# A change to a kernel

A Trainium2 kernel in Tile for eight cores. Each change is traced through the code before it is run; then its result is given, and at the end why.

## The inputs

The reference program's inputs, by name, type and shape, before any split over the cores:

~~~text
L0_attn_a_x: bfloat16 [8, 512, 256]
L0_attn_a_W_q: bfloat16 [256, 256]
L0_attn_a_W_k: bfloat16 [256, 256]
L0_attn_a_W_v: bfloat16 [256, 256]
L0_attn_b_q_w: bfloat16 [16, 64, 256]
L0_attn_b_q_b: bfloat16 [16, 1, 64]
L0_attn_b_k_w: bfloat16 [16, 64, 256]
L0_attn_b_k_b: bfloat16 [16, 1, 64]
L0_attn_b_v_w: bfloat16 [16, 64, 256]
L0_attn_b_v_b: bfloat16 [16, 1, 64]
L0_attn_b_l_w: bfloat16 [256, 1024]
L0_attn_b_l_b: bfloat16 [1, 256]
L0_ffn_W_r: bfloat16 [256, 256]
L0_ffn_W_k: bfloat16 [256, 256]
L0_ffn_W_v: bfloat16 [256, 256]
L0_ffn_mu_r: bfloat16 [256]
L0_ffn_mu_k: bfloat16 [256]
~~~

## The kernel

This version passes the check below.

~~~python
from contextlib import ExitStack
from concourse import bass, mybir
from concourse.masks import make_identity
from concourse.replica_groups import get_dma_mask_from_physical, logical_to_physical_core_id
BF = mybir.dt.bfloat16
F32 = mybir.dt.float32
AF = mybir.ActivationFunctionType
OP = mybir.AluOpType
AX = mybir.AxisListType
ET = mybir.EngineType
CORES = ("core_a", "core_b", "hbm")
L_MAX = 1e20
def input_shard_spec():
    return {"L0_attn_a_x": (CORES, None, None)}
def kernel(tc, ins, outs):
    nc = tc.nc
    out = outs[0]
    x_in = ins["L0_attn_a_x"]
    with tc.sbuf_pool(name="const", bufs=1) as cst, tc.sbuf_pool(name="rot", bufs=3) as rot, \
            tc.psum_pool(name="ps", bufs=1) as ps, tc.sbuf_pool(name="attn", bufs=2) as at, \
            tc.manual_schedule(engines={ET.PE, ET.Activation, ET.DVE, ET.Pool}):
        def bank(shape, dtype, name):
            return ps.tile(shape, dtype, name=name, tag="s", bufs=5)
        def bank2(shape, dtype, name):
            return ps.tile(shape, dtype, name=name, tag="pp", bufs=2)
        pid = nc.sync.partition_id()
        x_sb = cst.tile([128, 4, 256], BF, name="x_sb")
        xr = x_in[0].rearrange("(t p) d -> p t d", p=128)
        nc.sync.dma_start(out=x_sb[:, 0:2, :], in_=xr[:, 0:2, :])
        nc.scalar.dma_start(out=x_sb[:, 2:4, :], in_=xr[:, 2:4, :])
        nat = {}
        def load_nat(key, eng):
            t = cst.tile([128, 2, 256], BF, name="nat_" + key)
            eng.dma_start(out=t[:], in_=ins["L0_attn_a_W_" + key].rearrange("(c p) d -> p c d", p=128))
            nat[key] = t
        load_nat("k", nc.sync)
        load_nat("v", nc.scalar)
        load_nat("q", nc.sync)
        small = cst.tile([20, 128], BF, name="small")
        nc.sync.dma_start(out=small[16:18, :], in_=ins["L0_ffn_mu_r"].rearrange("(c p) -> c p", p=128))
        nc.sync.dma_start(out=small[18:20, :], in_=ins["L0_ffn_mu_k"].rearrange("(c p) -> c p", p=128))
        nc.sync.dma_start(out=small[0:8, :], in_=ins["L0_attn_b_q_b"].rearrange("(c h) o p -> c (h o p)", h=2))
        nc.sync.dma_start(out=small[8:16, :], in_=ins["L0_attn_b_k_b"].rearrange("(c h) o p -> c (h o p)", h=2))
        raw = {}
        for key in ("k", "r", "v"):
            raw[key] = cst.tile([128, 2, 256], BF, name="raw_" + key)
            for dc in range(2):
                nc.sync.dma_start(out=raw[key][:, dc, :], in_=ins["L0_ffn_W_" + key][:, dc * 128 : dc * 128 + 128], transpose=True)
        WB = {k: cst.tile([128, 2, 1024], BF, name="wb_" + k) for k in ("q", "k", "v")}
        for w in ("q", "k", "v"):
            for dc in range(2):
                src = ins["L0_attn_b_%s_w" % w].rearrange("h p d -> (h p) d")
                nc.sync.dma_start(out=WB[w][:, dc, :], in_=src[:, dc * 128 : dc * 128 + 128], transpose=True)
        vb_bc = cst.tile([128, 1024], BF, name="vb_bc")
        lb_bc = cst.tile([128, 256], BF, name="lb_bc")
        nc.sync.dma_start(out=lb_bc[:], in_=ins["L0_attn_b_l_b"].rearrange("o n -> (o n)").partition_broadcast(128))
        nc.sync.dma_start(out=vb_bc[:], in_=ins["L0_attn_b_v_b"].rearrange("h o p -> (o h p)").partition_broadcast(128))
        LWT = cst.tile([128, 9, 256], BF, name="lwt")
        for c in range(8):
            nc.sync.dma_start(out=LWT[:, c + 1, :], in_=ins["L0_attn_b_l_w"][:, c * 128 : c * 128 + 128], transpose=True)
        warm = cst.tile([128, 1], F32, name="warm")
        nhalf = cst.tile([128, 8], F32, name="nhalf")
        nc.vector.memset(nhalf[:], -0.5)
        nc.scalar.activation(out=warm[:], in_=nhalf[:, 0:1], func=AF.Exp)
        zeros = cst.tile([128, 512], BF, name="zeros")
        nc.vector.memset(zeros[:], 0.0)
        ident = cst.tile([128, 128], BF, name="ident")
        make_identity(nc, ident[:])
        accs = [ps.tile([128, 2, 256], F32, name="acc0")]
        idle = bank([128, 512], F32, "idle")
        def acc(t):
            return accs[t // 2][:, t % 2, :]
        def keep_warm(n):
            for _ in range(n):
                nc.tensor.matmul(idle[:], lhsT=zeros[:, 0:128], rhs=zeros[:], start=True, stop=True, skip_group_check=True)
        keep_warm(6)
        ones_c = cst.tile([128, 128], BF, name="ones_c")
        nc.gpsimd.memset(ones_c[:], 1.0 / 512.0)
        every = cst.tile([128, 8, 4, 256], BF, name="every")
        x4 = cst.tile([128, 4, 256], BF, name="x4")
        WT = {k: cst.tile([128, 2, 256], BF, name="wt_" + k) for k in ("q", "k", "v", "fk", "fr", "fv", "fk2", "fr2")}
        smallT = cst.tile([128, 20], F32, name="smallT")
        omu = cst.tile([128, 4], F32, name="omu")
        xT2 = cst.tile([128, 2, 513], BF, name="xT2")
        xT4 = cst.tile([128, 2, 513], BF, name="xT4")
        nc.gpsimd.memset(xT2[:, :, 0:1], 0.0)
        nc.gpsimd.memset(xT4[:, :, 0:1], 0.0)
        class LN:
            def __init__(self, src, xT, off, t0, n, tag):
                self.src, self.xT, self.off, self.t0, self.n, self.tag = src, xT, off, t0, n, "%s%d" % (tag, t0)
                self.st = cst.tile([128, n, 6], F32, name="st" + self.tag)
                self.mv = cst.tile([128, n, 2], F32, name="mv" + self.tag)
                self.rs = cst.tile([128, n], F32, name="rs" + self.tag)
                self.ve = cst.tile([128, n], F32, name="ve" + self.tag)
                self.xn = cst.tile([128, n, 256], BF, name="xn" + self.tag)
                self.pt = {}
            def bn(self, src=None):
                for i in range(self.n):
                    a = src(self.t0 + i) if src else self.src[:, self.t0 + i, :]
                    nc.vector.bn_stats(out=self.st[:, i, :], in_=a)
            def pow(self):
                for i in range(self.n):
                    self.agg(i)
                self.rsqrt()
            def agg(self, i):
                nc.vector.bn_aggr(out=self.mv[:, i, :], in_=self.st[:, i, :])
            def rsqrt(self):
                nc.vector.tensor_scalar(out=self.ve[:], in0=self.mv[:, :, 1], scalar1=1e-5, scalar2=None, op0=OP.add)
                nc.gpsimd.tensor_tensor(out=self.rs[:], in0=self.ve[:], in1=nhalf[:, 0 : self.n], op=OP.pow)
            def norm(self, i=None, src=None):
                for i in range(self.n) if i is None else [i]:
                    nc.vector.tensor_scalar(
                        out=self.xn[:, i, :], in0=src(self.t0 + i) if src else self.src[:, self.t0 + i, :], scalar1=self.mv[:, i, 0:1], scalar2=self.rs[:, i : i + 1],
                        op0=OP.subtract, op1=OP.mult,
                    )
            def tr(self, i, eng):
                pt = bank([128, 2, 128], BF, "pt" + self.tag)
                for dc in range(2):
                    nc.tensor.transpose(pt[:, dc, :], self.xn[:, i, dc * 128 : dc * 128 + 128], ident[:])
                c = self.off + (self.t0 + i) * 128
                if eng == "v":
                    nc.vector.tensor_copy(out=self.xT[:, :, c : c + 128], in_=pt[:])
                else:
                    nc.scalar.copy(out=self.xT[:, :, c : c + 128], in_=pt[:])
        xT1 = cst.tile([128, 2, 512], BF, name="xT1")
        a0, a1 = LN(x_sb, xT1, 0, 0, 2, "1"), LN(x_sb, xT1, 0, 2, 2, "1")
        ve1 = cst.tile([128, 4], F32, name="ve1")
        def center(a):
            a.bn()
            a.agg(0)
            a.agg(1)
            for i in range(2):
                nc.vector.tensor_scalar(out=a.xn[:, i, :], in0=x_sb[:, a.t0 + i, :], scalar1=a.mv[:, i, 0:1], scalar2=None, op0=OP.subtract)
        center(a0)
        center(a1)
        for a in (a0, a1):
            nc.vector.tensor_scalar(out=ve1[:, a.t0 : a.t0 + 2], in0=a.mv[:, :, 1], scalar1=1e-5, scalar2=None, op0=OP.add)
        ptw = {}
        def wtr(key, pool):
            ptw[key] = pool([128, 2, 256], BF, "ptw")
            for ec in range(2):
                for dc in range(2):
                    nc.tensor.transpose(ptw[key][:, dc, ec * 128 : ec * 128 + 128], nat[key][:, ec, dc * 128 : dc * 128 + 128], ident[:])
        wtr("k", bank)
        nc.scalar.copy(out=WT["k"][:], in_=ptw["k"][:])
        a0.tr(0, "s")
        wtr("v", bank2)
        a0.tr(1, "s")
        wtr("q", bank2)
        nc.scalar.copy(out=WT["v"][:], in_=ptw["v"][:])
        ss = cst.tile([128, 2, 4], F32, name="ss")
        ssc = cst.tile([128, 2, 4], F32, name="ssc")
        rn = cst.tile([128, 2, 4], F32, name="rn")
        kv = cst.tile([128, 4, 256], BF, name="kv")
        pg = acc(0)
        PR, PQ = {}, {}
        def a_mm(key, ps=(0, 1)):
            for p in ps:
                two = (bank2 if key == "q" else bank)([128, 2, 256], F32, "p" + key)
                PR[key, p] = two
                for i in range(2):
                    t = 2 * p + i
                    for dc in range(2):
                        nc.tensor.matmul(two[:, i, :], lhsT=xT1[:, dc, t * 128 : t * 128 + 128], rhs=WT[key][:, dc, :], start=dc == 0 and i == 0, stop=dc == 1, skip_group_check=True)
                    PQ[key, t] = two[:, i, :]
        vsb = cst.tile([128, 4, 256], BF, name="vsb")
        def a_sq(j, t):
            junk = rot.tile([128, 256], BF, name="junk")
            nc.scalar.activation(out=junk[:], in_=PQ["kq"[j], t], func=AF.Square, accum_out=ss[:, j, t : t + 1])
        def a_pow(j, t):
            v, sc = ve1[:, t : t + 2], ssc[:, j, t : t + 2]
            nc.vector.scalar_tensor_tensor(out=sc, in0=v, scalar=1e-24, in1=ss[:, j, t : t + 2], op0=OP.mult, op1=OP.max)
            if j == 0:
                nc.vector.tensor_tensor(out=sc, in0=sc, in1=v, op=OP.mult)
            nc.gpsimd.tensor_tensor(out=rn[:, j, t : t + 2], in0=ssc[:, j, t : t + 2], in1=nhalf[:, 0:2], op=OP.pow)
        def a_kv(t):
            nc.vector.scalar_tensor_tensor(out=kv[:, t, :], in0=PQ["k", t], scalar=rn[:, 0, t : t + 1], in1=vsb[:, t, :], op0=OP.mult, op1=OP.mult)
            nc.tensor.matmul(pg, lhsT=ones_c[:], rhs=kv[:, t, :], start=t == 0, stop=t == 3)
        def fscale(key, dc, eng=None):
            mu = 2 if key[0] == "k" else 0
            sc = omu[:, mu + dc : mu + dc + 1] if len(key) == 2 else smallT[:, 16 + mu + dc : 17 + mu + dc]
            if eng is None:
                nc.scalar.activation(out=WT["f" + key][:, dc, :], in_=raw[key[0]][:, dc, :], func=AF.Copy, scale=sc)
            else:
                eng.tensor_scalar(out=WT["f" + key][:, dc, :], in0=raw[key[0]][:, dc, :], scalar1=sc, scalar2=None, op0=OP.mult)
        a_mm("k", (0,))
        a_sq(0, 0)
        a_sq(0, 1)
        a1.tr(0, "v")
        a1.tr(1, "v")
        nc.vector.tensor_copy(out=WT["q"][:], in_=ptw["q"][:])
        a_pow(0, 0)
        a_mm("k", (1,))
        a_sq(0, 2)
        a_sq(0, 3)
        a_mm("v")
        nc.vector.tensor_copy(out=vsb[:, 0:2, :], in_=PR["v", 0][:])
        nc.scalar.copy(out=vsb[:, 2:4, :], in_=PR["v", 1][:])
        a_pow(0, 2)
        a_mm("q")
        for t in range(4):
            a_sq(1, t)
        keep_warm(3)
        a_kv(0)
        a_kv(1)
        a_pow(1, 0)
        a_kv(2)
        a_kv(3)
        a_pow(1, 2)
        QS = {}
        for t in range(2):
            QS[t] = rot.tile([128, 256], BF, name="qs", bufs=2)
            nc.vector.tensor_scalar(out=QS[t][:], in0=PQ["q", t], scalar1=rn[:, 1, t : t + 1], scalar2=None, op0=OP.mult)
        pts = bank([128, 20], BF, "pts")
        nc.tensor.transpose(pts[:], small[:], ident[0:20, 0:20])
        gf = cst.tile([128, 256], BF, name="gf")
        nc.scalar.copy(out=gf[:], in_=pg)
        qs2 = cst.tile([128, 256], BF, name="qs2")
        nc.scalar.activation(out=qs2[:], in_=PQ["q", 2], func=AF.Copy, scale=rn[:, 1, 2:3])
        nc.scalar.copy(out=smallT[:], in_=pts[:])
        keep_warm(11)
        x1 = cst.tile([128, 4, 256], BF, name="x1")
        b0, b1 = LN(x1, xT2, 1, 0, 2, "2"), LN(x1, xT2, 1, 2, 2, "2")
        QG = {}
        def x1_mul(t):
            QG[t] = rot.tile([128, 256], BF, name="qg", bufs=4)
            if t in QS:
                nc.vector.tensor_tensor(out=QG[t][:], in0=QS[t][:], in1=gf[:], op=OP.mult)
                return
            nc.vector.scalar_tensor_tensor(out=QG[t][:], in0=PQ["q", t], scalar=rn[:, 1, t : t + 1], in1=gf[:], op0=OP.mult, op1=OP.mult)
        def x1_add(t, eng):
            eng.tensor_tensor(out=x1[:, t, :], in0=QG[t][:], in1=x_sb[:, t, :], op=OP.add)
        x1_mul(0)
        x1_mul(1)
        QG[2] = rot.tile([128, 256], BF, name="qg", bufs=4)
        nc.gpsimd.tensor_tensor(out=QG[2][:], in0=qs2[:], in1=gf[:], op=OP.mult)
        nc.gpsimd.tensor_scalar(out=omu[:], in0=smallT[:, 16:20], scalar1=-1.0, scalar2=1.0, op0=OP.mult, op1=OP.add)
        x1_add(2, nc.gpsimd)
        x1_add(0, nc.vector)
        x1_add(1, nc.vector)
        for key in ("k", "k2", "r"):
            for dc in range(2):
                fscale(key, dc)
        b0.bn()
        b0.pow()
        x1_mul(3)
        nc.vector.bn_stats(out=b1.st[:, 0, :], in_=x1[:, 2, :])
        x1_add(3, nc.vector)
        b0.norm()
        nc.vector.bn_stats(out=b1.st[:, 1, :], in_=x1[:, 3, :])
        fscale("r2", 0, nc.gpsimd)
        b1.pow()
        b1.norm()
        class FFN:
            def __init__(self, src, dst, xT, t0, n, tag):
                self.src, self.dst, self.xT, self.t0, self.n, self.tag = src, dst, xT, t0, n, "%s%d" % (tag, t0)
                self.kact = cst.tile([128, 2, n * 128], BF, name="kact" + self.tag)
                self.rl = cst.tile([128, 2, n * 128], BF, name="rl" + self.tag)
                self.th = cst.tile([128, n, 256], BF, name="th" + self.tag)
                self.y = cst.tile([128, n, 256], BF, name="y" + self.tag)
            def k(self):
                c, w_ = self.t0 * 128, self.n * 128
                for e in range(2):
                    pk = bank([128, w_], F32, "pk" + self.tag)
                    n = 0
                    for w, off in (("fk", 1), ("fk2", 0)):
                        for dc in range(2):
                            nc.tensor.matmul(pk[:], lhsT=WT[w][:, dc, e * 128 : e * 128 + 128], rhs=self.xT[:, dc, off + c : off + c + w_], start=n == 0, stop=n == 3)
                            n += 1
                    nc.scalar.activation(out=self.rl[:, e, :], in_=pk[:], func=AF.Relu)
            def sq(self):
                for e in range(2):
                    nc.vector.tensor_tensor(out=self.kact[:, e, :], in0=self.rl[:, e, :], in1=self.rl[:, e, :], op=OP.mult)
            def r(self):
                pr = bank([128, self.n, 256], F32, "pr" + self.tag)
                for i in range(self.n):
                    c = (self.t0 + i) * 128
                    n = 0
                    for w, off in (("fr", 1), ("fr2", 0)):
                        for dc in range(2):
                            nc.tensor.matmul(pr[:, i, :], lhsT=self.xT[:, dc, off + c : off + c + 128], rhs=WT[w][:, dc, :], start=n == 0 and i == 0, stop=n == 3, skip_group_check=True)
                            n += 1
                nc.scalar.activation(out=self.th[:], in_=pr[:], func=AF.Tanh, scale=0.5)
            def o(self):
                self.po = bank2([128, self.n, 256], F32, "po" + self.tag)
                for i in range(self.n):
                    for e in range(2):
                        nc.tensor.matmul(self.po[:, i, :], lhsT=self.kact[:, e, i * 128 : i * 128 + 128], rhs=WT["fv"][:, e, :], start=e == 0 and i == 0, stop=e == 1, skip_group_check=True)
            def sq_act(self):
                nc.scalar.activation(out=self.kact[:], in_=self.rl[:], func=AF.Square)
            def y1(self, i):
                nc.vector.scalar_tensor_tensor(out=self.y[:, i, :], in0=self.th[:, i, :], scalar=1.0, in1=self.po[:, i, :], op0=OP.add, op1=OP.mult)
            def x1(self, i, eng):
                t = self.t0 + i
                eng.tensor_tensor(out=self.dst[:, t, :], in0=self.y[:, i, :], in1=self.src[:, t, :], op=OP.add)
            def fin(self):
                for i in range(self.n):
                    nc.vector.scalar_tensor_tensor(out=self.y[:, i, :], in0=self.th[:, i, :], scalar=1.0, in1=self.po[:, i, :], op0=OP.add, op1=OP.mult)
                for i in range(self.n):
                    t = self.t0 + i
                    nc.vector.tensor_tensor(out=self.dst[:, t, :], in0=self.y[:, i, :], in1=self.src[:, t, :], op=OP.add)
        x2 = cst.tile([128, 4, 256], BF, name="x2")
        f0, f1, f2 = FFN(x1, x2, xT2, 0, 2, "2"), FFN(x1, x2, xT2, 2, 1, "2"), FFN(x1, x2, xT2, 3, 1, "2")
        xT3 = cst.tile([128, 2, 512], BF, name="xT3")
        c0, c1, c2 = LN(x2, xT3, 0, 0, 2, "3"), LN(x2, xT3, 0, 2, 1, "3"), LN(x2, xT3, 0, 3, 1, "3")
        b0.tr(0, "s")
        b0.tr(1, "s")
        fscale("r2", 1)
        nc.scalar.mul(out=WT["fv"][:], in_=raw["v"][:], mul=0.5)
        keep_warm(1)
        f0.k()
        f0.sq()
        b1.tr(0, "s")
        b1.tr(1, "v")
        f0.r()
        f0.o()
        f0.y1(0)
        f0.y1(1)
        f0.x1(0, nc.vector)
        f0.x1(1, nc.vector)
        f1.k()
        f1.sq_act()
        f1.r()
        c0.bn()
        f2.k()
        f1.o()
        f2.sq_act()
        f1.y1(0)
        c0.agg(0)
        f1.x1(0, nc.vector)
        c0.agg(1)
        f2.r()
        c1.bn()
        f2.o()
        f2.y1(0)
        c0.rsqrt()
        c1.agg(0)
        f2.x1(0, nc.vector)
        c1.rsqrt()
        c2.bn()
        c2.pow()
        c0.norm()
        c1.norm()
        c2.norm()
        keep_warm(8)
        c0.tr(0, "s")
        c0.tr(1, "s")
        c1.tr(0, "s")
        c2.tr(0, "v")
        KQ0 = {}
        for w in ("q", "k"):
            KQ0[w] = bank([128, 256], F32, "kq0")
            for dc in range(2):
                nc.tensor.matmul(KQ0[w][:], lhsT=WB[w][:, dc, 0:128], rhs=xT3[:, dc, 0:256], start=dc == 0, stop=dc == 1)
        x3 = cst.tile([128, 4, 256], BF, name="x3")
        vv = cst.tile([128, 8, 4, 128], BF, name="vv")
        x2b = cst.tile([128, 4, 256], BF, name="x2b")
        lr = cst.tile([128, 130], F32, name="lr")
        def lsum(hp):
            return lr[:, hp * 8 : hp * 8 + 8].rearrange("p (k h) -> p k h", h=2)
        def rinv(hp):
            c = 64 if hp == 7 else 74 + hp * 8
            return lr[:, c : c + 8].rearrange("p (k h) -> p k h", h=2)
        QT, KT, E, VS, PC = {}, {}, {}, {}, {}
        CT = cst.tile([128, 9, 512], BF, name="cT")
        def proj(hp, w):
            pp = bank2([128, 512], F32, "pp" + w)
            for dc in range(2):
                nc.tensor.matmul(pp[:], lhsT=WB[w][:, dc, hp * 128 : hp * 128 + 128], rhs=xT3[:, dc, :], start=dc == 0, stop=dc == 1)
            d = at.tile([128, 512], BF, name=w + "T")
            b = hp + (8 if w == "k" else 0)
            nc.vector.tensor_scalar(out=d[:], in0=pp[:], scalar1=smallT[:, b : b + 1], scalar2=None, op0=OP.add)
            (QT if w == "q" else KT)[hp] = d
        def vproj(hp):
            pp = bank2([128, 4, 128], F32, "ppv")
            for t in range(4):
                for dc in range(2):
                    nc.tensor.matmul(pp[:, t, :], lhsT=xT3[:, dc, t * 128 : t * 128 + 128], rhs=WB["v"][:, dc, hp * 128 : hp * 128 + 128], start=dc == 0 and t == 0, stop=dc == 1, skip_group_check=True)
            nc.vector.tensor_tensor(
                out=vv[:, hp], in0=pp[:], in1=vb_bc[:, hp * 128 : hp * 128 + 128].unsqueeze(1).to_broadcast([128, 4, 128]), op=OP.add)
        S = {}
        def scores(g):
            hp, kb = divmod(g, 4)
            for h in range(2):
                s = bank([128, 512], F32, "sc")
                r = slice(h * 64, h * 64 + 64)
                nc.tensor.matmul(s[:], lhsT=KT[hp][r, kb * 128 : kb * 128 + 128], rhs=QT[hp][r, :], start=True, stop=True)
                S[g, h] = s
        def exps(g):
            hp, kb = divmod(g, 4)
            if kb == 0:
                E[hp] = [at.tile([128, 4, 512], BF, name="E%d" % h, bufs=3) for h in range(2)]
                VS[hp] = at.tile([128, 4, 128], BF, name="vs")
            for h in range(2):
                nc.scalar.activation(out=E[hp][h][:, kb, :], in_=S.pop((g, h))[:], func=AF.Exp, scale=0.125, accum_out=lsum(hp)[:, kb, h : h + 1])
        def vscale(hp, kbs):
            k0, k1 = kbs
            nc.vector.reciprocal(out=rinv(hp)[:, k0:k1, :], in_=lsum(hp)[:, k0:k1, :])
            for kb in range(k0, k1):
                nc.gpsimd.tensor_tensor(
                    out=VS[hp][:, kb, :].rearrange("p (h c) -> p h c", h=2),
                    in0=vv[:, hp, kb, :].rearrange("p (h c) -> p h c", h=2),
                    in1=rinv(hp)[:, kb, :].unsqueeze(2).to_broadcast([128, 2, 64]),
                    op=OP.mult,
                )
        def av(hp, kbs):
            if kbs[0] == 0:
                PC[hp] = bank2([128, 512], F32, "pc")
            for kb in range(*kbs):
                for h in range(2):
                    nc.tensor.matmul(PC[hp][h * 64 : h * 64 + 64, :], lhsT=VS[hp][:, kb, h * 64 : h * 64 + 64], rhs=E[hp][h][:, kb, :], start=kb == 0, stop=kb == 3)
        def ctx_evac(hp):
            nc.vector.tensor_copy(out=CT[:, hp + 1, :], in_=PC[hp][:])
        def outp(hp, ts):
            for t in range(*ts):
                nc.tensor.matmul(acc(t), lhsT=CT[:, hp + 1, t * 128 : t * 128 + 128], rhs=LWT[:, hp + 1, :], start=False, stop=hp == 7, skip_group_check=True)
        def first_kq():
            for w, D, b in (("q", QT, 0), ("k", KT, 8)):
                D[0] = at.tile([128, 512], BF, name=w + "T")
                p2 = bank2([128, 256], F32, "kq1")
                for dc in range(2):
                    nc.tensor.matmul(p2[:], lhsT=WB[w][:, dc, 0:128], rhs=xT3[:, dc, 256:512], start=dc == 0, stop=dc == 1)
                nc.scalar.activation(out=D[0][:, 0:256], in_=KQ0[w][:], func=AF.Identity, bias=smallT[:, b : b + 1])
                nc.vector.tensor_scalar(out=D[0][:, 256:512], in0=p2[:], scalar1=smallT[:, b : b + 1], scalar2=None, op0=OP.add)
        first_kq()
        for t in range(4):
            nc.gpsimd.tensor_tensor(out=x2b[:, t, :], in0=x2[:, t, :], in1=lb_bc[:], op=OP.add)
        def residual(p):
            for t in (2 * p, 2 * p + 1):
                nc.tensor.matmul(acc(t), lhsT=ident[:], rhs=x2b[:, t, :], start=t % 2 == 0, stop=False, skip_group_check=True)
        ones_1 = cst.tile([128, 1], F32, name="ones_1")
        nc.gpsimd.memset(ones_1[:], 1.0)
        nc.gpsimd.memset(LWT[:, 0, :], 0.0)
        nc.gpsimd.memset(CT[:, 0, :], 0.0)
        fine = cst.tile([1, 18], F32, name="fine")
        flag = cst.tile([1, 1], mybir.dt.int32, name="flag")
        P7 = []
        def av7(kbs):
            if kbs[0] == 0:
                P7.extend(bank2([128, 256], F32, "pc7") for _ in range(2))
            for kb in range(*kbs):
                for c in range(2):
                    for h in range(2):
                        nc.tensor.matmul(P7[c][h * 64 : h * 64 + 64, :], lhsT=VS[7][:, kb, h * 64 : h * 64 + 64], rhs=E[7][h][:, kb, c * 256 : c * 256 + 256], start=kb == 0, stop=kb == 3)
        pieces = [(t, p, p + 64) for t in range(4) for p in (0, 64)]
        stack = ExitStack()
        scores(0)
        scores(1)
        for hp in range(7):
            g = hp * 4
            if hp >= 1:
                vscale(hp - 1, (0, 4))
            exps(g)
            exps(g + 1)
            proj(hp + 1, "q")
            proj(hp + 1, "k")
            if hp == 1:
                residual(0)
            if hp >= 2:
                outp(hp - 2, (0, 2))
            vproj(hp)
            scores(g + 2)
            scores(g + 3)
            exps(g + 2)
            exps(g + 3)
            if hp >= 1:
                av(hp - 1, (0, 4))
                ctx_evac(hp - 1)
            if hp == 4:
                cc = stack.enter_context(tc.collective(replica_groups=[list(range(8))], shared_outs=[every[:]], sems=len(pieces)))
            scores(g + 4)
            scores(g + 5)
        vscale(6, (0, 4))
        exps(28)
        vproj(7)
        exps(29)
        nc.vector.tensor_reduce(out=lr[:, 72:73], in_=lr[:, 0:56], axis=AX.X, op=OP.add)
        nc.vector.tensor_reduce(out=lr[:, 73:74], in_=lr[:, 74:130], axis=AX.X, op=OP.add)
        outp(5, (0, 2))
        vscale(7, (0, 1))
        scores(30)
        exps(30)
        scores(31)
        av(6, (0, 4))
        ctx_evac(6)
        vscale(7, (1, 2))
        exps(31)
        outp(6, (0, 2))
        av7((0, 2))
        vscale(7, (2, 3))
        cnt = bank([1, 18], F32, "cnt")
        nc.vector.reciprocal(out=rinv(7)[:, 3:4, :], in_=lsum(7)[:, 3:4, :])
        nc.tensor.matmul(cnt[:], lhsT=ones_1[:], rhs=lr[:, 56:74], start=True, stop=True)
        av7((2, 3))
        nc.vector.tensor_tensor(
            out=VS[7][:, 3, :].rearrange("p (h c) -> p h c", h=2),
            in0=vv[:, 7, 3, :].rearrange("p (h c) -> p h c", h=2),
            in1=rinv(7)[:, 3, :].unsqueeze(2).to_broadcast([128, 2, 64]),
            op=OP.mult,
        )
        nc.vector.tensor_scalar(out=fine[:], in0=cnt[:], scalar1=L_MAX, scalar2=0.0, op0=OP.is_le, op1=OP.add, accum_out=flag[:])
        av7((3, 4))
        for c in range(2):
            nc.scalar.copy(out=CT[:, 8, c * 256 : c * 256 + 256], in_=P7[c][:])
        fv = nc.values_load(flag[0:1, 0:1])
        with tc.If(fv < 18, preferred_fallthrough_block=False):
            residual(0)
            fb = {w: cst.tile([128, 512], BF, name="fb_" + w) for w in ("q", "k")}
            fbb = cst.tile([128, 2], F32, name="fbb")
            fe = [cst.tile([128, 4, 512], BF, name="fe%d" % h) for h in range(2)]
            fvs = cst.tile([128, 4, 128], BF, name="fvs")
            fl = cst.tile([128, 4, 2], F32, name="fl")
            fr = cst.tile([128, 4, 2], F32, name="fr")
            mx = cst.tile([128, 1], F32, name="mx")
            nmx = cst.tile([128, 1], F32, name="nmx")
            with tc.For_i(0, 8) as i:
                for t in range(2):
                    nc.tensor.matmul(acc(t), lhsT=CT[:, bass.ds(i, 1), t * 128 : t * 128 + 128].rearrange("p o t -> p (o t)"), rhs=LWT[:, bass.ds(i, 1), :].rearrange("p o d -> p (o d)"), start=False, stop=False, skip_group_check=True)
                for n, w in enumerate(("q", "k")):
                    nc.vector.tensor_copy(out=fbb[:, n : n + 1], in_=smallT[:, bass.ds(i + 8 * n, 1)])
                    pp = bank2([128, 512], F32, "fpp")
                    for dc in range(2):
                        nc.tensor.matmul(pp[:], lhsT=WB[w][:, dc, bass.ds(i * 128, 128)], rhs=xT3[:, dc, :], start=dc == 0, stop=dc == 1)
                    nc.vector.tensor_scalar(out=fb[w][:], in0=pp[:], scalar1=fbb[:, n : n + 1], scalar2=None, op0=OP.add)
                for kb in range(4):
                    for h in range(2):
                        sc = bank([128, 512], F32, "fsc")
                        r = slice(h * 64, h * 64 + 64)
                        nc.tensor.matmul(sc[:], lhsT=fb["k"][r, kb * 128 : kb * 128 + 128], rhs=fb["q"][r, :], start=True, stop=True)
                        nc.vector.tensor_reduce(out=mx[:], in_=sc[:], axis=AX.X, op=OP.max)
                        nc.vector.tensor_scalar(out=nmx[:], in0=mx[:], scalar1=-0.125, scalar2=None, op0=OP.mult)
                        nc.scalar.activation(out=fe[h][:, kb, :], in_=sc[:], func=AF.Exp, scale=0.125, bias=nmx[:], accum_out=fl[:, kb, h : h + 1])
                nc.vector.reciprocal(out=fr[:], in_=fl[:])
                for kb in range(4):
                    nc.vector.tensor_tensor(
                        out=fvs[:, kb, :].rearrange("p (h c) -> p h c", h=2),
                        in0=vv[:, bass.ds(i, 1), kb, :].rearrange("p o (h c) -> p (o h) c", h=2),
                        in1=fr[:, kb, :].unsqueeze(2).to_broadcast([128, 2, 64]),
                        op=OP.mult,
                    )
                pc = bank2([128, 512], F32, "fpc")
                for kb in range(4):
                    for h in range(2):
                        nc.tensor.matmul(pc[h * 64 : h * 64 + 64, :], lhsT=fvs[:, kb, h * 64 : h * 64 + 64], rhs=fe[h][:, kb, :], start=kb == 0, stop=kb == 3)
                nc.vector.tensor_copy(out=CT[:, bass.ds(i + 1, 1), :].rearrange("p o t -> p (o t)"), in_=pc[:])
        outp(7, (0, 2))
        accs.append(bank([128, 2, 256], F32, "acc1"))
        residual(1)
        for hp in range(8):
            outp(hp, (2, 4))
        units = ((0, 1), (1, 1), (2, 1), (3, 1))
        d = [LN(x3, xT4, 1, t0, n, "4") for t0, n in units]
        g = [FFN(x3, x4, xT4, t0, n, "4") for t0, n in units]
        d[0].bn(acc)
        d[0].pow()
        d[1].bn(acc)
        for t in range(2):
            nc.scalar.copy(out=x3[:, t, :], in_=acc(t))
        d[1].pow()
        d[0].norm()
        d[0].tr(0, "s")
        nc.scalar.copy(out=x3[:, 2:4, :], in_=accs[1][:])
        g[0].k()
        d[1].norm()
        d[1].tr(0, "s")
        d[2].bn()
        d[2].pow()
        d[3].bn()
        d[3].pow()
        g[0].sq()
        g[0].r()
        d[2].norm()
        d[3].norm()
        g[0].o()
        g[0].fin()
        g[1].k()
        d[2].tr(0, "s")
        g[1].r()
        g[1].sq()
        g[1].o()
        g[1].fin()
        g[2].k()
        d[3].tr(0, "s")
        g[2].r()
        g[2].sq()
        g[2].o()
        g[2].fin()
        g[3].k()
        g[3].r()
        g[3].sq()
        g[3].o()
        g[3].fin()
        for arm in tc.SwitchCoreId([ET.Pool], n=128):
            rank = arm.logical % 8
            base = arm.logical - rank
            here = arm.pa.phys
            root = logical_to_physical_core_id(base, 0)
            if rank == 0:
                cc.wait_entry_barrier(synchronizes=[every[:]])
                for j, (t, p0, p1) in enumerate(pieces):
                    total = 0
                    for r in range(1, 8):
                        total += bin(get_dma_mask_from_physical(logical_to_physical_core_id(base + r, 0), root)).count("1")
                    cc.wait_inc(cc.sems[j], total, acquire=[every[p0:p1, :, t, :]])
                for t in range(4):
                    nc.gpsimd.dma_start(out=out[0, t * 128 : t * 128 + 128, :], in_=x4[:, t, :])
            else:
                for j, (t, p0, p1) in enumerate(pieces):
                    cc.remote_dma(
                        every[p0:p1, rank, t, :], x4[p0:p1, t, :],
                        remote_sem=cc.sems[j], pid=root % 8, routing_id=arm.pa.rid,
                        dma_engine_mask=get_dma_mask_from_physical(here, root))
        with tc.If(pid == 0, preferred_fallthrough_block=True):
            for t, p0, p1 in pieces:
                rows = slice(t * 128 + p0, t * 128 + p1)
                nc.sync.dma_start(out=out[1:8, rows, :].rearrange("b p d -> p b d"), in_=every[p0:p1, 1:8, t, :])
        stack.close()
~~~

## The check

Each version is built for the chip and then run in the instruction-level simulator with its race detector on. The run must end, and the outputs must be finite and agree with the reference within bounds. A version can fail by a data race, a semaphore race, a deadlock, NaN or inf, wrong values, a read of memory that it has not written, or a refusal by the build. The simulator fills memory that was never written with NaN and refuses most reads of bytes that still belong to an earlier tile. Tile gives a tile its slot at its first write; tiles of one tag take their slots in the order in which the code first writes them, while other ready work may be reordered; a deadlock over slots is found when the kernel is built.

## Change 1, to the kernel above

~~~diff
--- before.py
+++ after.py
@@ -458,9 +458,9 @@
                 residual(0)
             if hp >= 2:
                 outp(hp - 2, (0, 2))
-            vproj(hp)
             scores(g + 2)
             scores(g + 3)
+            vproj(hp)
             exps(g + 2)
             exps(g + 3)
             if hp >= 1:
@@ -485,6 +485,11 @@
         ctx_evac(6)
         vscale(7, (1, 2))
         exps(31)
+        accs.append(bank([128, 2, 256], F32, "acc1"))
+        def keep_warm_7(n):
+            for _ in range(n):
+                nc.tensor.matmul(accs[1][:], lhsT=zeros[:, 0:128], rhs=zeros[:], start=True, stop=True, skip_group_check=True)
+        keep_warm_7(3)
         outp(6, (0, 2))
         av7((0, 2))
         vscale(7, (2, 3))
@@ -500,6 +505,7 @@
         )
         nc.vector.tensor_scalar(out=fine[:], in0=cnt[:], scalar1=L_MAX, scalar2=0.0, op0=OP.is_le, op1=OP.add, accum_out=flag[:])
         av7((3, 4))
+        keep_warm_7(2)
         for c in range(2):
             nc.scalar.copy(out=CT[:, 8, c * 256 : c * 256 + 256], in_=P7[c][:])
         fv = nc.values_load(flag[0:1, 0:1])
@@ -544,7 +550,6 @@
                         nc.tensor.matmul(pc[h * 64 : h * 64 + 64, :], lhsT=fvs[:, kb, h * 64 : h * 64 + 64], rhs=fe[h][:, kb, :], start=kb == 0, stop=kb == 3)
                 nc.vector.tensor_copy(out=CT[:, bass.ds(i + 1, 1), :].rearrange("p o t -> p (o t)"), in_=pc[:])
         outp(7, (0, 2))
-        accs.append(bank([128, 2, 256], F32, "acc1"))
         residual(1)
         for hp in range(8):
             outp(hp, (2, 4))
@@ -564,10 +569,10 @@
         d[1].norm()
         d[1].tr(0, "s")
         d[2].bn()
+        g[0].sq()
         d[2].pow()
         d[3].bn()
         d[3].pow()
-        g[0].sq()
         g[0].r()
         d[2].norm()
         d[3].norm()
~~~

### Trace

1. The diff, hunk by hunk.
 - Hunk 1: `vproj(hp)` moves after `scores(g + 2)`, `scores(g + 3)`. Tags "pp" and "s", PE and DVE order.
 - Hunk 2: `accs.append(bank(... "acc1"))` moves up to after `exps(31)`; `keep_warm_7(3)` writes `accs[1]`. Tag "s", one bank.
 - Hunk 3: `keep_warm_7(2)` after `av7((3, 4))`.
 - Hunk 4: the old append goes.
 - Hunk 5: `g[0].sq()` moves before `d[2].pow()` on DVE.

2. Hunk 1. Could the move close a cycle over "pp" (2 slots)? The order of first writes in that tag is still proj q, proj k, vproj, then `pc`. Tag "s" holds scores only, in the same order. `scores(g + 2)` reads `KT[hp]`, `QT[hp]`, made one trip earlier (by `first_kq` for hp 0), not `vv`.
 At hp=0 the slots in "s" go to (0,0),(0,1),(1,0),(1,1),(2,0); then (2,1) waits for `exps(0)`, and (3,x) for `exps(0)` and `exps(1)`, both earlier on ACT and fed by earlier PE work. At hp=3 and hp=6 the same four-deep pattern repeats.
 `vv[:, hp]` is first read by `vscale(hp, ...)` in the next trip or, for 6, after the loop. Its writer still precedes it in the code. Closed.

3. Hunk 2, slots. First writes in "s" run ...(29,0),(29,1),(30,0),(30,1),(31,0),(31,1),acc1,cnt. With five slots, acc1 follows four score tiles, so at worst it needs the slot of (29,1), released by `exps(29)`. That ACT work depends on nothing after acc1 on PE. `cnt` then needs (30,0), released by `exps(30)`. Neither wait leads back to PE, so there is no cycle. PSUM remains 1 + 5 + 2 = 8 banks.

4. Does the early append redirect any `acc(t)`? `outp(6, (0, 2))`, `outp(7, (0, 2))` and `residual(0)` use t = 0, 1, hence `accs[0]`. Only t = 2, 3 index `accs[1]`, and those come after the If. The name exists before every use.

5. Is the warm matmul legal? `accs[1][:]` is [128, 2, 256] fp32, 2048 bytes per partition, exactly one bank; `rhs=zeros[:]` is [128, 512], `lhsT` [128, 128]. Both sides have 512 columns and the Trainium skill's PSUM page allows 512 fp32 in one bank. The ranks differ, 3-D against 2-D, and no printed matmul has that mix. The output is contiguous, so the hardware pattern is sound; whether the builder compares shapes or counts cannot be settled from the printed lines. `zeros` was set early by DVE memset and lives in `cst`.

6. Do the zeros or bits spoil the sums in acc1? Each warm matmul has start=True, so no earlier data enters. `residual(1)` begins with t=2, `start=t % 2 == 0` true, which clears the bits of the whole bank, as the Trainium skill's PSUM page says. t=3 has start=False, finds clear bits and overwrites the zeros in columns 256..511. `outp` for hp 0..7 then adds to both halves. All are TensorE writes, and that page has matmuls complete in program order. Values equal the old ones.

7. Could the warm writes collide with a reader? The bank came from a score tile read by ACT; the slot's release gates the first write. Nobody reads acc1 until `d[2]`'s source copy `x3[:, 2:4, :]`, which comes after all `outp`. `keep_warm_7(2)` lies between `av7` and the If and touches only that bank; `P7` and `accs[0]` are other banks.

8. The fallback branch. acc1 is now live across it, leaving four "s" slots at most. The loop writes eight `fsc` tiles per trip: fifth waits for the first's `exps`-like activation, which depends only on its own matmul, reduce and scale. Trip 0, 3 and 7 are alike. `cnt` is released by the `fine` instruction. acc0 already lives across this If. Closed.

9. Hunk 5. `g[0].sq()` on DVE reads `rl`, written by ACT after `g[0].k()`. ACT's chain there is x3 copies, `d[0].tr` copy, x3[2:4], two Relu; it needs `d[0].norm`, earlier on DVE, and `residual(1)`/`outp`. None needs `d[2].pow()` or `d[3]`. `kact` is read by `g[0].o()`, still later. No cycle, no stale read.

10. Weighing. Slots, bits, order and fallback hold. The riskiest new access is the matmul into `accs[1][:]`; `start=t % 2 == 0` in `residual(1)` closes its values, while only its 3-D output against a 2-D operand leaves a small doubt about the build. The forecast is a pass.

Verdict before the run: it passes the check (chance of passing: 82 in 100).

### Result

The version deadlocked.

~~~text
concourse.bass_interp.DeadlockException: Deadlock detected!
Tile fsc_1172 (needed by I-1135, BassTileConditionalBlock from kernel.py::512) is waiting for a slot of tag 's' of pool 'ps' (bufs=5); only 1 of that tag's slots is held (by acc1_1093), but this control-flow block can't start until as many are free as its body uses.
If the tiles on a line above must be live at the same time, raise bufs= for their tag or give some of them another tag.
Core 0, ins I-1227, InstMatmult from kernel.py::416 deadlocked waiting for instruction I-1226, InstTensorCopy from kernel.py::551 to complete in instruction I-1227
Core 0, ins I-1227, InstMatmult from kernel.py::416 deadlocked waiting for instruction I-1135, BassTileConditionalBlock from kernel.py::512 to start in instruction I-1227
Core 0, ins I-1227, InstMatmult from kernel.py::416 deadlocked waiting for instruction I-1137, InstMatmult from kernel.py::430 to start in instruction I-1227
Core 0, ins I-1227, InstMatmult from kernel.py::416 deadlocked waiting for instruction I-1161, InstMatmult from kernel.py::524 to start in instruction I-1227
Core 0, ins I-1227, InstMatmult from kernel.py::416 deadlocked waiting for instruction I-1160, InstMatmult from kernel.py::524 to start in instruction I-1227
Core 0, ins I-1227, InstMatmult from kernel.py::416 deadlocked waiting for instruction I-1136, InstMatmult from kernel.py::430 to start in instruction I-1227
Core 0, ins I-1228, InstMatmult from kernel.py::416 deadlocked waiting for instruction I-1226, InstTensorCopy from kernel.py::551 to complete in instruction I-1228
Core 0, ins I-1228, InstMatmult from kernel.py::416 deadlocked waiting for instruction I-1227, InstMatmult from kernel.py::416 to start in instruction I-1228
Core 0, ins I-1228, InstMatmult from kernel.py::416 deadlocked waiting for instruction I-1137, InstMatm
~~~

## Trying a fix

The message names `fsc_1172`, needed by the conditional block I-1135: `acc1_1093` holds one slot of tag "s", and the block cannot start until as many slots are free as its body uses. The fallback makes 4 * 2 = 8 `fsc` tiles per trip over `bufs=5`, so it likely asks for all five; four are free. Change 1 moved the `accs.append` line above the If, while `outp` and `residual(1)` use acc1 below it. Its release therefore lies behind the block that waits for it. I-1227 (`outp`) and I-1137 (`residual`) only queue behind; the message is cut. One cure is to give the warm matmuls a bank whose last use precedes the If. A tile of their own, with acc1 made below the If, gives that and leaves the fallback untouched.

~~~diff
--- before.py
+++ after.py
@@ -486,8 +486,8 @@
         vscale(7, (1, 2))
         exps(31)
-        accs.append(bank([128, 2, 256], F32, "acc1"))
+        idle7 = bank([128, 512], F32, "idle7")
         def keep_warm_7(n):
             for _ in range(n):
-                nc.tensor.matmul(accs[1][:], lhsT=zeros[:, 0:128], rhs=zeros[:], start=True, stop=True, skip_group_check=True)
+                nc.tensor.matmul(idle7[:], lhsT=zeros[:, 0:128], rhs=zeros[:], start=True, stop=True, skip_group_check=True)
         keep_warm_7(3)
         outp(6, (0, 2))
@@ -551,4 +551,5 @@
                 nc.vector.tensor_copy(out=CT[:, bass.ds(i + 1, 1), :].rearrange("p o t -> p (o t)"), in_=pc[:])
         outp(7, (0, 2))
+        accs.append(bank([128, 2, 256], F32, "acc1"))
         residual(1)
         for hp in range(8):
~~~

The last use of `idle7` is `keep_warm_7(2)`, before the If, so all five "s" slots can be free when the block starts. acc1 is first written by `residual(1)`, as in the passing kernel. `idle7` is never read, like `idle`, and has its shape; `cnt` still finds a slot after `exps(30)`. PSUM stays at 1 + 5 + 2 = 8 banks. The moved `vproj` and `g[0].sq()` could hide a second fault, but their recounted waits point backwards. A pass is likely. Chance of passing: 90 in 100.

The patched version was refused by the build.

~~~text
(TensorScalarPtr: I-1119)Source Kernel "test_kernel:timed_kernel"File "kernel.py",line 506 [INTERNAL_ERROR] [NCC_IXCG995] DveReadAccumulator output must be a floating-point type, but it is Dtype::int32 - Please open a support ticket at https:/issues/new. You may also be able to obtain more information using the 'XLA_IR_DEBUG' and 'XLA_HLO_DEBUG' environment variables.
~~~

### A second try, on top of the first

The first fault is gone: no deadlock is reported, and the version now reaches a refusal by the build. NCC_IXCG995 belongs to I-1119 at line 506, six lines above the If at 512. That is the `tensor_scalar` into `fine` with `accum_out=flag[:]`, and `flag` is made as `mybir.dt.int32`. The Trainium skill's page on DVE scalar operands says that an accumulator read fails a type check at compile time on int32. Neither change 1 nor the first patch wrote that line; why the kernel above came through with it cannot be told from the message. One repair is to supply a floating-point accumulator output and still hand `values_load` an int32. The count is at most 18, exact in fp32, so a `tensor_copy` into `flag` converts it. The other `accum_out` operands, `ss`, `lsum(hp)` and `fl`, are F32 already.

~~~diff
--- before.py
+++ after.py
@@ -435,4 +435,5 @@
         fine = cst.tile([1, 18], F32, name="fine")
         flag = cst.tile([1, 1], mybir.dt.int32, name="flag")
+        flag_f = cst.tile([1, 1], F32, name="flag_f")
         P7 = []
         def av7(kbs):
@@ -504,5 +505,6 @@
             op=OP.mult,
         )
-        nc.vector.tensor_scalar(out=fine[:], in0=cnt[:], scalar1=L_MAX, scalar2=0.0, op0=OP.is_le, op1=OP.add, accum_out=flag[:])
+        nc.vector.tensor_scalar(out=fine[:], in0=cnt[:], scalar1=L_MAX, scalar2=0.0, op0=OP.is_le, op1=OP.add, accum_out=flag_f[:])
+        nc.vector.tensor_copy(out=flag[:], in_=flag_f[:])
         av7((3, 4))
         keep_warm_7(2)
~~~

The accumulator output is now F32, as the build demands, and `flag` still holds the same whole number for `fv < 18`. The new copy follows on DVE, waits only for `fine`'s instruction, and precedes `values_load`; it takes no PSUM slot, and `flag_f` adds 4 bytes of data per partition. Left over are a further refusal by the build behind this one, and a race or wrong value that the full run may show for the first time. A pass is likely. Chance of passing: 86 in 100.

The patched version passed the check.

The run confirms that both patches together pass the check; the patched version was not run on a chip. The patch cures the slot fault and keeps both warm calls, but gives up the early acc1. The first try has I-1137 "only queue behind" the block. Line 430 is the matmul in `residual`, and I-1136 and I-1137, numbered right after the block I-1135, are its two matmuls for `residual(0)`, inside the block. No run shows why the kernel above passed with the int32 `accum_out=flag[:]`, nor tests hunks 1 and 5 alone.

## Why change 1 failed

The rule that decides the case comes from the message: a control-flow block cannot start until as many slots of a tag are free as its body uses. Before the change, the append stood after the block, so no tag "s" tile had to live across it. In change 1 the first write of acc1, which takes the slot, is in `keep_warm_7(3)` before the block, and its later uses in `residual(1)` and `outp` are after it.

The second refusal has its own rule, by its message: the output of `DveReadAccumulator`, here `accum_out=flag[:]` at line 506, must be a floating-point type. The F32 `flag_f` meets it, and the copy supplies the integer.

On a chip. The build stops while the instructions are being ordered, so no program exists and nothing reaches a chip.

The trace in hindsight. Step 8 went wrong. It saw that acc1 is "now live across it, leaving four "s" slots at most", and that the body writes eight `fsc` tiles. It then let the "fifth" wait for the first's activation, as in straight-line code. It assumed that slots are handed out one by one inside the block, whereas the block needs them free before it starts.

Its support, "acc0 already lives across this If", does not carry over: `ps.tile([128, 2, 256], F32, name="acc0")` does not use tag "s", and the body allocates no tile of its tag. In step 10's "Slots, bits, order and fallback hold", the claims on slots and fallback rest on step 8 and fall with it, and so does the forecast of a pass.

Step 3's count holds for the straight-line code: acc1 takes the slot of (29,1), with four score tiles between them. Step 5's doubt about ranks is not settled by the pass: the patched version writes the 2-D `idle7`. The failing version's 3-D output got as far as the ordering of instructions, and the run stopped there. No step looked at the dtype of `flag`, which the change left alone.

To carry over. When a tile's first write moves ahead of an If or loop and its last use stays behind it, count the slots that the block's body uses of that tag against `bufs` less the tiles held across that the body does not use, since the block must have them all before it starts.
